# A change to a kernel

A Trainium2 kernel in Tile for eight cores. Each change is traced through the code before it is run; then its result is given, and at the end why.

## The inputs

From the reference program:

~~~python
kernel_name = 'mk_prb_d2_jaxref_r8_509bee'
~~~

The reference program's inputs, by name, type and shape, before any split over the cores:

~~~text
L0_attn_encodings: bfloat16 [32, 256, 128]
L0_attn_attn_W: bfloat16 [128, 384]
L0_attn_attn_b: bfloat16 [384]
L0_attn_out_W: bfloat16 [128, 128]
L0_attn_out_b: bfloat16 [128]
L0_ffn_Wg: bfloat16 [8, 128]
L0_ffn_W1: bfloat16 [8, 512, 128]
L0_ffn_b1: bfloat16 [8, 512]
L0_ffn_W2: bfloat16 [8, 128, 512]
L0_ffn_b2: bfloat16 [8, 128]
L1_attn_W_qkv: bfloat16 [384, 128]
L1_ffn_shared_up: bfloat16 [512, 128]
L1_ffn_shared_gate: bfloat16 [512, 128]
L1_ffn_shared_down: bfloat16 [128, 512]
L1_ffn_routed_up: bfloat16 [7, 512, 128]
L1_ffn_routed_gate: bfloat16 [7, 512, 128]
L1_ffn_routed_down: bfloat16 [7, 128, 512]
L1_ffn_router_w: bfloat16 [7, 128]
~~~

## The kernel

This version passes the check below. Parts that the changes do not touch are left out, as marked.

~~~python
import concourse.bass as bass
import concourse.tile as tile
from concourse import mybir
from concourse.kernels.custom_comms.mesh import tile_mesh_allgather_device
F32 = mybir.dt.float32
BF = mybir.dt.bfloat16
HF = mybir.dt.float16
I32 = mybir.dt.int32
ALU = mybir.AluOpType
AF = mybir.ActivationFunctionType
AX = mybir.AxisListType
ET = mybir.EngineType
# ... lines 13 to 15 left out
def kernel(tc, ins, outs):
    nc = tc.nc
    out = outs[0]
    PE, ACT, DVE, POOL, SP = nc.tensor, nc.scalar, nc.vector, nc.gpsimd, nc.sync
    with tc.tile_pool(name="cst", bufs=1) as cst, \
         tc.tile_pool(name="wk", bufs=1) as wk, \
         tc.tile_pool(name="rot", bufs=3) as rot, \
         tc.tile_pool(name="drm", bufs=1, space=bass.MemoryType.DRAM) as drm, \
         tc.tile_pool(name="psA", bufs=2, space=bass.MemoryType.PSUM) as psA, \
         tc.tile_pool(name="psB", bufs=2, space=bass.MemoryType.PSUM) as psB, \
         tc.tile_pool(name="psC", bufs=2, space=bass.MemoryType.PSUM) as psC, \
         tc.manual_schedule(engines={ET.PE, ET.Activation, ET.DVE, ET.Pool}):
        def pm(shape, dt=F32, name="m"):
            return psB.tile(shape, dt, name=name, tag="m")
        def pl(shape, dt=F32, name="s"):
            return psA.tile(shape, dt, name=name, tag="s")
        def pa(shape, dt=F32, name="acc"):
            return psC.tile(shape, dt, name=name, tag="acc")
        def sb(shape, dt, name, tag=""):
            return cst.tile(shape, dt, name=name, tag=tag or name)
        x_sb = sb([128, 8, 128], BF, "x_sb")
        xin = ins["L0_attn_encodings"].rearrange("b (p r) d -> p b (r d)", r=2)
        xv = x_sb[:].rearrange("p (b r) d -> p b (r d)", r=2)
        aw = sb([128, 384], BF, "aw")
        ab = sb([1, 384], BF, "ab")
        wg = sb([8, 128], BF, "wg")
# ... lines 42 to 44 left out
        SP.dma_start(out=ab[:], in_=ins["L0_attn_attn_b"][:].unsqueeze(0))
        SP.dma_start(out=xv[:, 2:4], in_=xin[:, 2:4])
        SP.dma_start(out=wg[:], in_=ins["L0_ffn_Wg"][:, :])
        ACT.preload_act_table_set("natural_log_exp_and_others")
        ow = sb([128, 128], BF, "ow")
        SP.dma_start(out=ow[:], in_=ins["L0_attn_out_W"][:, :])
        ob = sb([1, 128], BF, "ob")
        SP.dma_start(out=ob[:], in_=ins["L0_attn_out_b"][:].unsqueeze(0))
        b1n = sb([32, 128], BF, "b1n")
        SP.dma_start(out=b1n[:], in_=ins["L0_ffn_b1"].rearrange("e (c p) -> (e c) p", p=128))
# ... lines 55 to 65 left out
        wqkv1 = sb([128, 3, 128], BF, "wqkv1")
        SP.dma_start(out=wqkv1[:], in_=ins["L1_attn_W_qkv"].rearrange("(t p) d -> p t d", p=128))
        rw = sb([7, 128], BF, "rw")
        SP.dma_start(out=rw[:], in_=ins["L1_ffn_router_w"][:, :])
        SP.dma_start_transpose(out=gt[:, :, 3584:], in_=ins["L1_ffn_shared_gate"][:, :])
        SP.dma_start_transpose(out=ut[:, :, 3584:], in_=ins["L1_ffn_shared_up"][:, :])
        SP.dma_start_transpose(out=dt_[:, :, 896:], in_=ins["L1_ffn_shared_down"][:, :])
# ... lines 73 to 78 stand in the diff
        DVE.memset(vm[:], 0.0)
        ones = sb([1, 128], BF, "ones")
        DVE.memset(ones[:], 1.0)
        idf = sb([128, 128], F32, "idf")
        POOL.memset(idf[:], 1.0)
        POOL.affine_select(out=idf[:], in_=idf[:], compare_op=ALU.is_equal, fill=0.0, base=0,
                           pattern=[[-1, 128]], channel_multiplier=1)
        idh = sb([128, 128], HF, "idh")
        POOL.tensor_copy(idh[:], idf[:])
        mk = sb([128, 4], F32, "mk")
        mkb = sb([128, 4, 4], F32, "mkb")
        POOL.memset(mkb[:], 1.0)
        POOL.affine_select(out=mkb[:], in_=mkb[:], compare_op=ALU.is_ge, fill=0.0, base=0,
                           pattern=[[-32, 4], [-8, 4]], channel_multiplier=1)
        POOL.affine_select(out=mkb[:], in_=mkb[:], compare_op=ALU.is_ge, fill=0.0, base=7,
                           pattern=[[32, 4], [8, 4]], channel_multiplier=-1)
        POOL.tensor_tensor(mkb[:, 0:2, :], mkb[:, 0:2, :], mkb[:, 2:4, :], ALU.add)
# ... lines 96 to 100 left out
        ident = sb([128, 128], BF, "ident")
        utri = sb([128, 128], HF, "utri")
        iotas = sb([128, 64, 8], HF, "iotas")
        onesq = sb([128, 128], HF, "onesq")
# ... lines 105 to 107 left out
        def consts2():
            POOL.tensor_copy(ident[:], idf[:])
            POOL.memset(utri[:], 1.0)
            POOL.affine_select(out=utri[:], in_=utri[:], compare_op=ALU.is_gt, fill=0.0, base=0,
# ... lines 112 to 122 left out
        def vcopy(o, i):
            DVE.tensor_copy(o, i)
        def acopy(o, i):
            ACT.activation(o, i, AF.Copy)
        def ln_stats(src, cs, tag):
            n = len(cs)
            st = wk.tile([128, n, 6], F32, name=tag + "st")
            mv = wk.tile([128, n, 2], F32, name=tag + "mv")
            for i, c in enumerate(cs):
# ... lines 132 to 135 left out
        def ln_apply(src, dst, cs, mv, rstd):
            for i, c in enumerate(cs):
                DVE.tensor_scalar(dst[:, c, :], src[:, c, :], mv[:, i, 0:1], rstd[:, i:i + 1],
                                  ALU.subtract, ALU.mult)
        class Route:
            def __init__(self, n, ne, tag, eps, gp):
                self.n, self.ne, self.tag, self.eps, self.gp = n, ne, tag, eps, gp
                self.mask = self.t([128, n, 8], "mask", HF)
                if ne < 8:
                    POOL.memset(self.mask[:], 0.0)
            def t(self, shape, name, dt=F32):
                return wk.tile(shape, dt, name=self.tag + name)
            def bc(self, a):
                return a.unsqueeze(2).to_broadcast([128, self.n, self.ne])
            def choose(self, lp, rstd):
                n, ne = self.n, self.ne
                lg = lp[:, :, 0:ne]
                m1 = self.t([128, n], "m1")
                DVE.reduce_max(m1[:], lg, axis=AX.X)
                d = self.t([128, n, ne], "d")
                DVE.tensor_tensor(d[:], lg, self.bc(m1[:]), ALU.subtract)
                t = self.t([128, n, ne], "t")
                DVE.tensor_scalar(t[:], d[:], 0.0, -1e35, ALU.is_ge, ALU.mult)
                DVE.tensor_tensor(t[:], t[:], d[:], ALU.add)
                m2 = self.t([128, n], "m2")
                DVE.reduce_max(m2[:], t[:], axis=AX.X)
                DVE.tensor_tensor(self.mask[:, :, 0:ne], d[:], self.bc(m2[:]), ALU.is_ge)
                self.dr = self.t([128, n, ne], "dr")
                DVE.tensor_tensor(self.dr[:], d[:], self.bc(rstd), ALU.mult)
            def rank(self):
                n = self.n
                mflat = self.mask[:].rearrange("p c e -> p (c e)")
                self.rp = pm([128, 2, n * 8], name="rp")
                PE.matmul(self.rp[:, 0, :], utri[:], mflat, start=True, stop=True)
                PE.matmul(self.rp[:, 1, :], onesq[:], mflat, start=True, stop=True)
            def slots(self):
                n, gp = self.n, self.gp
                DVE.scalar_tensor_tensor(gp[:, :, 8:16], self.mask[:], 1000.0,
                                         self.rp[:, 0, :].rearrange("p (c e) -> p c e", e=8), ALU.mult, ALU.add)
                self.mx = self.t([128, 8], "mx")
                DVE.reduce_max(self.mx[:], self.rp[:, 1, :].rearrange("p (c e) -> p e c", e=8), axis=AX.X)
            def spill(self):
                n, gp, mx = self.n, self.gp, self.mx
                DVE.tensor_tensor(mx[:], mx[:], etie[:], ALU.subtract)
                top = self.t([128, 1], "top")
                DVE.reduce_max(top[:], mx[:], axis=AX.X)
                self.hs = self.t([128, 8], "hs")
                DVE.tensor_scalar(self.hs[:], mx[:], top[:], None, ALU.is_ge)
                self.hb = self.hs[:].unsqueeze(1).to_broadcast([128, n, 8])
                v = self.t([128, n, 8], "v")
                DVE.tensor_tensor(v[:], gp[:, :, 8:16], self.hb, ALU.mult)
                p7 = self.t([128, n], "p7")
                DVE.reduce_sum(p7[:], v[:], axis=AX.X)
                DVE.tensor_scalar_add(gp[:, :, 15], p7[:], -64.0)
            def spill_index(self):
                ei = self.t([128, 8], "ei")
                DVE.tensor_tensor(ei[:], self.hs[:], etie[:], ALU.mult)
                es = self.t([128, 1], "es")
                DVE.reduce_sum(es[:], ei[:], axis=AX.X)
# ... lines 195 to 204 stand in the diff
                DVE.reduce_sum(s[:], D[:], axis=AX.X)
                if self.eps:
                    s2 = self.t([128, n], "s2")
                    DVE.reduce_sum(s2[:], E[:], axis=AX.X)
                    DVE.scalar_tensor_tensor(s[:], s2[:], self.eps, s[:], ALU.mult, ALU.add)
                r = self.t([128, n], "r")
                DVE.reciprocal(r[:], s[:])
                DVE.tensor_tensor(gp[:, :, 0:ne], D[:], self.bc(r[:]), ALU.mult)
                if ne < 8:
                    v = self.t([128, n, 7], "v2")
                    DVE.tensor_tensor(v[:], gp[:, :, 0:7], self.hs[:, 0:7].unsqueeze(1).to_broadcast([128, n, 7]), ALU.mult)
                    g7 = self.t([128, n], "g7")
                    DVE.reduce_sum(g7[:], v[:], axis=AX.X)
                    DVE.tensor_copy(gp[:, :, 7], g7[:])
# ... lines 219 to 240 stand in the diff
                    SP.dma_start(out=self.rep[64 * r:64 * r + 64, h], in_=src.unsqueeze(0).to_broadcast([64, 16, 256]))
            def scatter(self, e, h):
                DVE.scalar_tensor_tensor(self.PwT[:, e, 2 * h:2 * h + 2, :].rearrange("k b t -> k (b t)"),
                                         self.rep[:, h, 8 + e, :], scol[:], self.rep[:, h, e, :],
                                         ALU.is_equal, ALU.mult)
            def combine(self, o, b, e, y, bo, stop):
                for r in range(2):
                    PE.matmul(o[r][:, bo, :], self.PwT[64 * r:64 * r + 64, e, b, :], y[64 * r:64 * r + 64, :],
                              start=False, stop=stop, skip_group_check=True)
        xn = sb([128, 8, 128], HF, "xn")
        xT = sb([128, 4, 128, 2], HF, "xT")
        xTf = xT[:].rearrange("d b p r -> d (b p r)")
        xsT = sb([128, 8, 128], BF, "xsT")
        wq = sb([128, 3, 128], BF, "wq")
        qT = sb([128, 1024], HF, "qT", "qT")
        km = [sb([128, 1024], HF, f"km{j}") for j in range(4)]
        bcol = sb([128, 2], F32, "bcol")
        bvb = sb([128, 1], BF, "bvb")
        rs0 = sb([128, 8], F32, "rs0")
        awr = aw[:].rearrange("k (h t d) -> k t h d", t=3, d=8)
# ... lines 261 to 276 stand in the diff
                POOL.tensor_copy(abp[:, i, :].rearrange("o (h d) -> o h d", d=8),
                                 ab[:].rearrange("o (h t d) -> o t h d", t=3, d=8)[:, t, :, :])
            bp = pm([128, 512], name="bp")
            for i in range(2):
                PE.matmul(bp[:, i:i + 1], abp[:, i, :], ones[:, 0:1], start=True, stop=True)
            DVE.tensor_copy(bcol[:, 0:2], bp[:, 0:2])
# ... lines 283 to 307 stand in the diff
        aTf = aT[:].rearrange("d b p r -> d (b p r)")
        units = [(b, j, g2) for b in range(4) for j in range(4) for g2 in range(2)]
        ops = {}
        dmax = sb([128, 4], F32, "dmax")
        def qk(u):
            b, j, g2 = units[u]
            q0 = b * 256
            S = pl([128, 2, 512], name="S")
            for gi in range(2):
                rs = slice(32 * (g2 * 2 + gi), 32 * (g2 * 2 + gi) + 32)
                PE.matmul(S[:, gi, 0:128], km[j][rs, q0 + 128:q0 + 256], qT[rs, q0 + 128:q0 + 256],
                          start=True, stop=True)
            for gi in range(2):
                rs = slice(32 * (g2 * 2 + gi), 32 * (g2 * 2 + gi) + 32)
                PE.matmul(S[:, gi, 128:384], km[j][rs, q0:q0 + 128], qT[rs, q0:q0 + 256],
                          start=True, stop=True)
            Pt = Pts[u % 6]
            ACT.activation(Pt[:], S[:, :, 0:384], AF.Exp, scale=8.0 ** -0.5)
            dg = Pt[:, :, 0:256].rearrange("p g (b k) -> p g b k", k=128)
            POOL.affine_select(out=dg, in_=dg, compare_op=ALU.is_ge, fill=0.0, base=0,
                               pattern=[[0, 2], [0, 2], [1, 128]], channel_multiplier=-1)
        def pv(t):
            b, j, _ = units[2 * t]
            if b not in ops:
                ops[b] = pa([128, 2, 256], name="op")
            op = ops[b]
            for blk in range(2):
                for w in range(2):
                    for i in range(4):
                        Pt = Pts[(2 * t + i // 2) % 6][:, i % 2, :]
                        lhsT = vm[:, j, 2 * b + blk, i, :] if w == 0 else om[:, j, :]
                        o = op[32 * i:32 * i + 32, w, 0:256] if blk == 0 else op[32 * i:32 * i + 32, w, 128:256]
# ... lines 340 to 364 stand in the diff
        b1T = sb([128, 32], F32, "b1T")
        wvT = sb([128, 128], BF, "wvT")
        A1 = sb([128, 128], BF, "A1")
        crow = sb([1, 4, 128], BF, "crow")
        R = {}
        def centred(w, n, name):
# ... lines 371 to 390 stand in the diff
        def logits0():
            R["lp"] = pm([128, 8, 8], name="lp")
            for c in range(8):
# ... lines 394 to 447 stand in the diff
                m = 4 // (nb // 2)
                hp = pl([128, m, n], name="hp")
                for i in range(m):
                    hc = t * m + i
                    PE.matmul(hp[:, i, :], w1t[:, 0, e * 512 + hc * 128:e * 512 + hc * 128 + 128], xs,
                              start=True, stop=True)
                for i in range(m):
                    hc = t * m + i
                    ACT.activation(hT[e][:, hc, 0:n], hp[:, i, :], AF.Gelu, bias=b1T[:, e * 4 + hc:e * 4 + hc + 1])
                yield
        def y0(e, b0, nb):
            yp = pm([128, 4, 128], name="yp")
            if e not in ys:
                ys[e] = sb([128, 4, 128], HF, f"ys0_{e}", f"ys{e}")
            for b in range(nb):
# ... lines 463 to 469 stand in the diff
                o = pa([128, 4, 128], name="o0")
                o0.append(o)
                PE.matmul(o[:].rearrange("p a b -> p (a b)"), ones[:, 0:128], crow[:].rearrange("o a b -> o (a b)"),
                          start=True, stop=False, skip_group_check=True)
            for r in range(2):
                for b in range(4):
                    PE.matmul(o0[r][:, b, :], d0.gpT[:, b, :], b2p[:, r, :], start=False, stop=False,
                              skip_group_check=True)
            for r in range(2):
                for b in range(4):
                    PE.matmul(o0[r][:, b, :], aT[:, b, :, r], ow[:], start=False, stop=False, skip_group_check=True)
        def comb0(e, b0, nb):
            for b in range(b0, b0 + nb):
                d0.combine(o0, b, e, ys[e][:, b, :], b, e == 7)
        x1 = sb([128, 8, 128], F32, "x1")
        x1v = x1[:].rearrange("p (b r) d -> p b r d", r=2)
        xsv = x_sb[:].rearrange("p (b r) d -> p b r d", r=2)
        xm = sb([128, 8, 128], HF, "xm")
        xT1 = sb([128, 1024], HF, "xT1")
        qT1 = sb([128, 1024], HF, "qT1", "qT")
        v1 = sb([128, 8, 128], BF, "v1")
        gp1 = sb([128, 8, 16], HF, "gp1")
        d1 = Dispatch(gp1, xm, sb([128, 8, 512], HF, "xg1", "vm"), sb([128, 8, 4, 128], HF, "PwT1", "PwT"), "gpT1")
        pT = sb([128, 4, 2, 2, 128], BF, "pT")
        spilled = {}
        rts = [Route(4, 7, f"r1{h}", 1e-9, gp1[:, 4 * h:4 * h + 4, :]) for h in range(2)]
        wfull = {}
        def lead1(h):
# ... lines 498 to 505 stand in the diff
                PE.transpose(tpf[:, i, :], x1[:, c, :], idf[:])
            x1T = rot.tile([128, 4, 128], F32, name="x1T", bufs=1)
            acopy(x1T[:], tpf[:])
            mv = ln_stats(x1, cs, f"l1{h}")
            ve = wk.tile([128, 4], F32, name=f"l1ve{h}")
            DVE.tensor_scalar_add(ve[:], mv[:, :, 1], 1e-5)
# ... lines 512 to 551 stand in the diff
            ereg = SP.value_load(ex[0:1, 0:1], min_val=0, max_val=6)
            SP.dma_start(out=gx[:], in_=gt[:, 0, bass.ds(ereg * 512, 512)])
# ... lines 554 to 580 stand in the diff
                    for kb in range(2):
                        PE.transpose(tp[:, kb, qb, :], Pns[i][:, qb, kb * 128:(kb + 1) * 128], ident[:])
                acopy(pT[:, b, :, :, :], tp[:])
                yield
        def advance(g, n=1):
            for _ in range(n):
                if next(g, "end") == "end":
                    return False
            return True
        def drain(g):
# ... lines 591 to 629 stand in the diff
        def swiglu(g_, u_, rhs, dst, k):
            hp = pl([128, 2, 2, 256], name="hp1")
            for t, w in ((0, g_), (1, u_)):
                for i in range(2):
                    hc = 2 * k + i
                    PE.matmul(hp[:, t, i, :], w[:, hc * 128:hc * 128 + 128], rhs, start=True, stop=True)
            sg = rot.tile([128, 2, 256], BF, name="sg")
            ACT.activation(sg[:], hp[:, 0, :, :], AF.Silu)
            DVE.tensor_tensor(dst[:, 2 * k:2 * k + 2, :], sg[:], hp[:, 1, :, :], ALU.mult)
# ... lines 639 to 641 left out
        def y1(e, half):
            if e % 2 == 0:
                yp1[e // 2] = pm([128, 2, 2, 128], name="yp1")
                Y1[e // 2] = sb([128, 2, 2, 128], BF, f"ys1_{e // 2}_{half}", f"ys{e // 2 + 4 * half}")
            yp = yp1[e // 2]
            for bi in range(2):
                for hc in range(4):
                    PE.matmul(yp[:, e % 2, bi, :], hT[e][:, hc, bi * 128:(bi + 1) * 128],
                              dt_[:, hc, e * 128:(e + 1) * 128] if e < 7 else spilled[half][2][:, hc, :],
                              start=(hc == 0), stop=(hc == 3))
            if e % 2 == 1:
                acopy(Y1[e // 2][:], yp[:])
        def o1_base(half):
            o1[half] = [pa([128, 2, 128], name="o1") for r in range(2)]
            for r in range(2):
                o = o1[half][r]
                first = True
                for bi in range(2):
                    b = half * 2 + bi
                    for kb in range(2):
                        PE.matmul(o[:, bi, :], pT[:, b, kb, r, :], v1[:, 2 * b + kb, :], start=first, stop=False,
                                  skip_group_check=True)
                        first = False
                    for hc in range(4):
                        PE.matmul(o[:, bi, :], hs[b][:, hc, r * 128:(r + 1) * 128],
                                  dt_[:, hc, 896:1024], start=False, stop=False, skip_group_check=True)
        def comb1(p, half):
            for i in range(2):
                for bi in range(2):
                    d1.combine(o1[half], half * 2 + bi, 2 * p + i, Y1[p][:, i, bi, :], bi, p == 3)
        def shared1(half):
            for b in (2 * half, 2 * half + 1):
                for k in range(2):
                    swiglu(gs, us, xT1[:, b * 256:(b + 1) * 256], hs[b], k)
                    yield
# ... lines 677 to 689 stand in the diff
                    if k == 1 and e >= 4 and e % 2 == 0:
                        comb1(e // 2 - 2, half)
                    yield
            y1(7, half)
            d1.scatter(6, half)
            d1.scatter(7, half)
            comb1(2, half)
            comb1(3, half)
        def finish1(half):
            bs = slice(half * 2, half * 2 + 2)
            for r in range(2):
                DVE.tensor_tensor(minev[:, bs, r, :], o1[half][r][:], x1v[:, bs, r, :], ALU.add)
            hv = slice(half * 4, half * 4 + 4)
            tile_mesh_allgather_device(tc, every[:, half], mine[:, hv, :].rearrange("p c d -> p (c d)"),
                                       "R p f -> S p R f", replica_groups=GROUP)
            for r in range(8):
                SP.dma_start(out=ov[:, r, 2 * half:2 * half + 2, :],
# ... lines 707 to 720 stand in the diff
        for _ in experts1(1):
            pass
        finish1(1)
~~~

## The check

Each version is built for the chip and then run in the instruction-level simulator with its race detector on. The run must end, and the outputs must be finite and agree with the reference within bounds. A version can fail by a data race, a semaphore race, a deadlock, NaN or inf, wrong values, a read of memory that it has not written, or a refusal by the build. The simulator fills memory that was never written with NaN and refuses most reads of bytes that still belong to an earlier tile. Tile gives a tile its slot at its first write; tiles of one tag take their slots in the order in which the code first writes them, while other ready work may be reordered; a deadlock over slots is found when the kernel is built. The race detector takes semaphore waits and drains, with what follows from them, as order. Queue order serves between TensorE's matmuls and transposes, except in the row-tile case below; on another engine it does not order a compute instruction's write after an earlier compute instruction's read, whatever the distance. It also counts as data races, when nothing orders them, two engines on one PSUM bank and 32-partition quadrant, reads included; two matmuls from different row tiles of one tiling mode into one bank and quadrant; and two Pool instructions in which different Q7 cores both read or both write the same 16 partitions, the cores being counted from each operand's start partition. A wait on an engine's compute instruction covers its earlier compute instructions. Most reads of SBUF or PSUM bytes last written under another tensor's name are refused, padding included.

## Change 1, to the kernel above

~~~diff
--- before.py
+++ after.py
@@ -73,6 +73,12 @@
         SP.dma_start_transpose(out=gt[:, :, 0:3584], in_=ins["L1_ffn_routed_gate"].rearrange("e h d -> (e h) d"))
         SP.dma_start_transpose(out=ut[:, :, 0:3584], in_=ins["L1_ffn_routed_up"].rearrange("e h d -> (e h) d"))
         SP.dma_start_transpose(out=dt_[:, :, 0:896], in_=ins["L1_ffn_routed_down"].rearrange("e d h -> (e d) h"))
+        wz = sb([128, 512], BF, "wz")
+        DVE.memset(wz[:], 0.0)
+        def warm(n):
+            wp = pl([128, 512], name="wp")
+            for _ in range(n):
+                PE.matmul(wp[:], wz[:, 0:128], wz[:], start=True, stop=True)
         epsc = sb([128, 1], F32, "epsc")
         DVE.memset(epsc[:], 1e-5)
         vm = sb([128, 4, 8, 4, 32], HF, "vm")
@@ -195,10 +201,12 @@
                 ex = self.t([128, 1], "ex", I32)
                 DVE.tensor_scalar_mul(ex[:], es[:], 64.0)
                 return ex
+            def expw(self):
+                self.E = self.t([128, self.n, self.ne], "E")
+                ACT.activation(self.E[:], self.dr[:], AF.Exp)
             def weights(self):
                 n, ne, gp = self.n, self.ne, self.gp
-                E = self.t([128, n, ne], "E")
-                ACT.activation(E[:], self.dr[:], AF.Exp)
+                E = self.E
                 D = self.t([128, n, ne], "D")
                 DVE.tensor_tensor(D[:], self.mask[:, :, 0:ne], E[:], ALU.mult)
                 s = self.t([128, n], "s")
@@ -219,22 +227,29 @@
         class Dispatch:
             def __init__(self, gp, xn, xgT, PwT, name):
                 self.gp, self.xn, self.xgT, self.PwT = gp, xn, xgT, PwT
+                self.P, self.g, self.tp = {}, {}, {}
                 self.gpT = sb([32, 4, 128], HF, name)
                 self.rows_d = drm.tile([2, 32, 2, 128], HF, name=name + "d")
                 self.rep = sb([128, 2, 16, 256], HF, name + "r", "reps")
-            def gather(self, c, evac):
+            def build(self, c):
                 P = rot.tile([128, 64, 8], HF, name="P", bufs=3)
+                self.P[c] = P
                 pb = self.gp[:, c, 8:16].unsqueeze(1).to_broadcast([128, 64, 8])
                 DVE.tensor_tensor(P[:], iotas[:], pb, ALU.is_equal)
+            def gather(self, c):
                 gp = pm([128, 512], name="gp")
-                PE.matmul(gp[:], self.xn[:, c, :], P[:].rearrange("p s e -> p (s e)"), start=True, stop=True)
-                evac(self.xgT[:, :, c * 64:(c + 1) * 64], gp[:].rearrange("p (s e) -> p e s", e=8))
+                self.g[c] = gp
+                PE.matmul(gp[:], self.xn[:, c, :], self.P[c][:].rearrange("p s e -> p (s e)"), start=True, stop=True)
+            def evac(self, c, eng):
+                eng(self.xgT[:, :, c * 64:(c + 1) * 64], self.g[c][:].rearrange("p (s e) -> p e s", e=8))
             def rows(self, h):
                 tp = pm([32, 2, 128], HF, name="tpg")
                 for i in range(2):
                     b = 2 * h + i
                     PE.transpose(tp[:, i, :], self.gp[:, 2 * b:2 * b + 2, :].rearrange("p c v -> p (c v)"), idh[:])
-                DVE.tensor_copy(self.gpT[:, 2 * h:2 * h + 2, :], tp[:])
+                self.tp[h] = tp
+            def rows_out(self, h):
+                DVE.tensor_copy(self.gpT[:, 2 * h:2 * h + 2, :], self.tp[h][:])
                 SP.dma_start(out=self.rows_d[h], in_=self.gpT[:, 2 * h:2 * h + 2, :])
                 for r in range(2):
                     src = self.rows_d[h, 16 * r:16 * r + 16].rearrange("v b t -> v (b t)")
@@ -261,16 +276,19 @@
         mv0 = {}
         def stats0(b):
             mv0[b] = ln_stats(x_sb, (2 * b, 2 * b + 1), f"l0{b}")
+        def rstd0(b):
             lnv = wk.tile([128, 2], F32, name=f"l0lv{b}")
             ACT.activation(lnv[:], mv0[b][:, :, 1], AF.Ln, bias=epsc[:])
             ACT.activation(rs0[:, 2 * b:2 * b + 2], lnv[:], AF.Exp, scale=-0.5)
         def apply0(b):
             ln_apply(x_sb, xn, (2 * b, 2 * b + 1), mv0[b], rs0[:, 2 * b:2 * b + 2])
-        def xT0(b, evac):
-            tp = pm([128, 2, 128], HF, name="tp")
+        T = {}
+        def xT0(b):
+            T["xT", b] = pm([128, 2, 128], HF, name="tp")
             for i in range(2):
-                PE.transpose(tp[:, i, :], xn[:, 2 * b + i, :], idh[:])
-            evac(xT[:, b, :, :].rearrange("d p r -> d r p"), tp[:])
+                PE.transpose(T["xT", b][:, i, :], xn[:, 2 * b + i, :], idh[:])
+        def xT0o(b, evac):
+            evac(xT[:, b, :, :].rearrange("d p r -> d r p"), T["xT", b][:])
         def bias_prep():
             abp = sb([1, 2, 128], BF, "abp")
             for i, t in enumerate((0, 2)):
@@ -283,25 +301,32 @@
             DVE.tensor_copy(bvb[:], bp[:, 1:2])
         def qk0(b):
             sl = slice(b * 256, (b + 1) * 256)
-            kp = pm([128, 256], name="kp")
-            PE.matmul(kp[:], wq[:, 1, :], xTf[:, sl], start=True, stop=True)
-            qp = pm([128, 256], name="qp")
-            PE.matmul(qp[:], wq[:, 0, :], xTf[:, sl], start=True, stop=True)
-            DVE.tensor_scalar_mul(km[0][:, sl], kp[:], mk[:, 0:1])
+            T["k", b] = pm([128, 256], name="kp")
+            PE.matmul(T["k", b][:], wq[:, 1, :], xTf[:, sl], start=True, stop=True)
+            T["q", b] = pm([128, 256], name="qp")
+            PE.matmul(T["q", b][:], wq[:, 0, :], xTf[:, sl], start=True, stop=True)
+        def qk0o(b):
+            sl = slice(b * 256, (b + 1) * 256)
+            kp, qp = T["k", b], T["q", b]
             if b == 0:
+                DVE.tensor_scalar_mul(km[0][:, sl], kp[:], mk[:, 0:1])
                 ACT.activation(qT[:, sl], qp[:], AF.Identity, bias=bcol[:, 0:1])
                 ACT.activation(km[2][:, sl], kp[:], AF.Copy, scale=mk[:, 2:3])
+                for j in (1, 3):
+                    DVE.tensor_scalar_mul(km[j][:, sl], kp[:], mk[:, j:j + 1])
             else:
+                kT = rot.tile([128, 256], HF, name="kT", bufs=1)
+                vcopy(kT[:], kp[:])
                 DVE.tensor_scalar_add(qT[:, sl], qp[:], bcol[:, 0:1])
-                DVE.tensor_scalar_mul(km[2][:, sl], kp[:], mk[:, 2:3])
-            for j in (1, 3):
-                DVE.tensor_scalar_mul(km[j][:, sl], kp[:], mk[:, j:j + 1])
+                for j in range(4):
+                    DVE.tensor_scalar_mul(km[j][:, sl], kT[:], mk[:, j:j + 1])
         def v0(b):
-            vp = pm([128, 2, 128], name="vp")
+            vp = T["v", b] = pm([128, 2, 128], name="vp")
             for i in range(2):
                 c = b * 2 + i
                 PE.matmul(vp[:, i, :], xTf[:, c * 128:(c + 1) * 128], wq[:, 2, :], start=True, stop=True)
-            vv = vp[:].rearrange("p c (i j d) -> p c i j d", j=4, d=8)
+        def v0o(b):
+            vv = T["v", b][:].rearrange("p c (i j d) -> p c i j d", j=4, d=8)
             for j in range(4):
                 DVE.tensor_copy(vm[:, j, b * 2:b * 2 + 2, :, 8 * j:8 * j + 8], vv[:, :, :, j, :])
         aT = sb([128, 4, 128, 2], HF, "aT")
@@ -340,25 +365,37 @@
                         PE.matmul(o, lhsT, Pt[:, 128:384] if blk == 0 else Pt[:, 0:128],
                                   start=(j == 0 and blk == 0 and w == 0), stop=(j == 3 and blk == 1),
                                   skip_group_check=True, tile_position=(0, 32 * i))
-        def att_out(b):
+        recs = {}
+        def att_rec(b):
             op = ops[b]
             lnd = rot.tile([128, 256], F32, name="lnd", bufs=2)
             ACT.activation(lnd[:], op[:, 1, :], AF.Ln)
             rec = rot.tile([128, 256], F32, name="rec", bufs=2)
             ACT.activation(rec[:], lnd[:], AF.Exp, scale=-1.0)
-            DVE.tensor_tensor(aTf[:, b * 256:(b + 1) * 256], op[:, 0, :], rec[:], ALU.mult)
+            recs[b] = lnd, rec
+        def att_out(b):
+            lnd, rec = recs[b]
+            DVE.tensor_tensor(aTf[:, b * 256:(b + 1) * 256], ops[b][:, 0, :], rec[:], ALU.mult)
             junk = rot.tile([128, 256], BF, name="junk", bufs=1)
             DVE.tensor_tensor_reduce(junk[:], lnd[:], lnd[:], 1.0, 0.0, ALU.mult, ALU.max, dmax[:, b:b + 1])
         for t in (1, 0, 2):
             POOL.tensor_copy(wq[:, t, :].rearrange("k (h d) -> k h d", d=8), awr[:, t, :, :])
         stats0(0)
+        rstd0(0)
+        DVE.tensor_tensor(mk[:], mkb[:, 0, :], mkb[:, 1, :], ALU.add)
         apply0(0)
-        xT0(0, acopy)
-        DVE.tensor_tensor(mk[:], mkb[:, 0, :], mkb[:, 1, :], ALU.add)
+        warm(8)
+        xT0(0)
+        xT0o(0, acopy)
+        warm(1)
         bias_prep()
         stats0(1)
+        qk0(0)
+        warm(2)
+        rstd0(1)
+        qk0o(0)
         apply0(1)
-        qk0(0)
+        v0(0)
         consts2()
         wgh = sb([128, 2, 8], HF, "wgh")
         rwT = sb([128, 8], F32, "rwT")
@@ -371,20 +408,21 @@
             sm = wk.tile([n, 1], F32, name=name + "sm")
             DVE.reduce_sum(sm[:], w[:], axis=AX.X)
             DVE.tensor_scalar_mul(sm[:], sm[:], -1.0 / 128.0)
-            wc = wk.tile([n, 128], F32, name=name + "wc")
-            DVE.tensor_scalar_add(wc[:], w[:], sm[:])
-            tw = pm([128, 8], name="tw")
-            PE.transpose(tw[:, 0:n], wc[:], idf[0:n, 0:n])
-            return tw
-        def prep0():
-            tw = centred(wg, 8, "wg")
+            T[name] = wk.tile([n, 128], F32, name=name + "wc")
+            DVE.tensor_scalar_add(T[name][:], w[:], sm[:])
+        def centredT(n, name):
+            T[name + "T"] = pm([128, 8], name="tw")
+            PE.transpose(T[name + "T"][:, 0:n], T[name][:], idf[0:n, 0:n])
+        def prep0o():
+            tw = T["wgT"]
             DVE.tensor_copy(wgh[:, 0, :], tw[:])
             DVE.tensor_tensor(wgh[:, 1, :], tw[:], wgh[:, 0, :], ALU.subtract)
         def xsT0(h):
-            tp = pm([128, 4, 128], BF, name="tpx")
+            T["xs", h] = pm([128, 4, 128], BF, name="tpx")
             for i in range(4):
-                PE.transpose(tp[:, i, :], x_sb[:, 4 * h + i, :], ident[:])
-            DVE.tensor_copy(xsT[:, 4 * h:4 * h + 4, :], tp[:])
+                PE.transpose(T["xs", h][:, i, :], x_sb[:, 4 * h + i, :], ident[:])
+        def xsT0o(h):
+            DVE.tensor_copy(xsT[:, 4 * h:4 * h + 4, :], T["xs", h][:])
         gp0 = sb([128, 8, 16], HF, "gp0")
         r0 = Route(8, 8, "r0", None, gp0)
         d0 = Dispatch(gp0, xn, sb([128, 8, 512], HF, "xg0"), sb([128, 8, 4, 128], HF, "PwT0", "PwT"), "gpT0")
@@ -394,54 +432,59 @@
                 for w in range(2):
                     PE.matmul(R["lp"][:, c, :], xsT[:, c, :], wgh[:, w, :], start=(w == 0), stop=(w == 1))
         def prep1():
-            tw = pm([128, 512], BF, name="tw")
-            PE.transpose(tw[:, 16:48], b1n[:], ident[0:32, 0:32])
-            DVE.tensor_copy(b1T[:], tw[:, 16:48])
-            bp = pm([128, 512], name="bp")
-            PE.matmul(bp[0:1, 128:256], bvb[:], ow[:], start=True, stop=True)
-            DVE.tensor_tensor(crow[:], bp[0:1, 128:256].unsqueeze(1).to_broadcast([1, 4, 128]),
+            T["b1"] = pm([128, 512], BF, name="tw")
+            PE.transpose(T["b1"][:, 16:48], b1n[:], ident[0:32, 0:32])
+            T["cr"] = pm([128, 512], name="bp")
+            PE.matmul(T["cr"][0:1, 128:256], bvb[:], ow[:], start=True, stop=True)
+        def prep1o():
+            DVE.tensor_copy(b1T[:], T["b1"][:, 16:48])
+            DVE.tensor_tensor(crow[:], T["cr"][0:1, 128:256].unsqueeze(1).to_broadcast([1, 4, 128]),
                               ob[:].unsqueeze(1).to_broadcast([1, 4, 128]), ALU.add)
         def prep2():
-            tw = pm([128, 128], BF, name="tw")
-            PE.transpose(tw[:], wqkv1[:, 2, :], idb)
-            DVE.tensor_copy(wvT[:], tw[:])
-            ap_ = pm([128, 512], name="ap_")
-            PE.matmul(ap_[:, 0:128], wqkv1[:, 0, :], wqkv1[:, 1, :], start=True, stop=True)
-            DVE.tensor_copy(A1[:], ap_[:, 0:128])
-        def prep3():
-            tw = centred(rw, 7, "rw")
-            DVE.tensor_copy(rwT[:, 0:7], tw[:, 0:7])
-        idb = ident[:]
-        fill = {
-            0: [lambda: v0(0)], 1: [lambda: xT0(1, vcopy)], 2: [lambda: qk0(1)], 3: [lambda: v0(1)],
-            4: [prep0, lambda: stats0(2), lambda: apply0(2)], 5: [lambda: xsT0(0), lambda: stats0(3)],
-            6: [lambda: xT0(2, vcopy)], 7: [lambda: qk0(2)], 8: [lambda: v0(2), lambda: xsT0(1)],
-            9: [logits0, lambda: r0.choose(R["lp"], rs0[:])], 10: [lambda: apply0(3)],
-            11: [r0.rank, r0.slots], 12: [r0.weights], 13: [lambda: xT0(3, vcopy)],
-            14: [lambda: qk0(3), lambda: d0.rows(0)], 15: [lambda: v0(3), lambda: d0.rows(1)],
-            26: [prep1], 28: [prep2], 30: [prep3],
-        }
-        fill[9].insert(0, lambda: None)
+            T["wv"] = pm([128, 128], BF, name="tw")
+            PE.transpose(T["wv"][:], wqkv1[:, 2, :], ident[:])
+            T["A1"] = pm([128, 512], name="ap_")
+            PE.matmul(T["A1"][:, 0:128], wqkv1[:, 0, :], wqkv1[:, 1, :], start=True, stop=True)
+        def prep2o():
+            DVE.tensor_copy(wvT[:], T["wv"][:])
+            DVE.tensor_copy(A1[:], T["A1"][:, 0:128])
+        fill = {}
+        def at(u, f, *a):
+            fill.setdefault(u, []).append(lambda: f(*a))
+        at(0, v0o, 0)
+        at(0, xT0, 1), at(1, xT0o, 1, vcopy), at(2, qk0, 1), at(3, qk0o, 1), at(4, v0, 1), at(5, v0o, 1)
+        at(1, stats0, 2), at(2, rstd0, 2), at(4, apply0, 2), at(5, xT0, 2), at(6, xT0o, 2, vcopy)
+        at(7, qk0, 2), at(8, qk0o, 2), at(9, v0, 2), at(10, v0o, 2)
+        at(4, centred, wg, 8, "wg"), at(6, centredT, 8, "wg"), at(7, prep0o)
+        at(6, stats0, 3), at(7, rstd0, 3), at(9, apply0, 3)
+        at(6, xsT0, 0), at(7, xsT0o, 0), at(8, xsT0, 1), at(9, xsT0o, 1)
+        at(10, logits0), at(11, lambda: r0.choose(R["lp"], rs0[:])), at(12, r0.expw), at(13, r0.rank)
+        at(14, r0.slots), at(14, r0.weights)
+        at(12, xT0, 3), at(13, xT0o, 3, vcopy), at(15, qk0, 3), at(16, qk0o, 3), at(17, v0, 3), at(18, v0o, 3)
+        for h in range(2):
+            at(17 + h, d0.rows, h), at(18 + h, d0.rows_out, h)
         for c in range(8):
-            fill.setdefault(16 + 2 * c - (c > 5), []).append(lambda c=c: d0.gather(c, vcopy))
+            u = 15 + 3 * c // 2 + (c > 1)
+            at(u, d0.build, c), at(u + 2, d0.gather, c), at(u + 3, d0.evac, c, vcopy)
+        at(20, prep1), at(21, prep1o)
+        for b in range(4):
+            at(8 * b + 12, att_rec, b), at(8 * b + 14, att_out, b)
         for u in range(32):
             qk(u)
             if u % 2 == 1 and u >= 5:
                 pv(u // 2 - 2)
-                if (u // 2 - 2) % 4 == 3:
-                    att_out((u // 2 - 2) // 4)
             for f in fill.get(u, []):
                 f()
         pv(14)
         pv(15)
+        att_rec(3)
         att_out(3)
-        NF = 4
+        NF = 2
         xg0 = d0.xgT
         hT = {}
         ys = {}
-        halves = ((0, 4), (0, 2), (2, 2))
         def h0(e, b0, nb):
-            hT[e] = rot.tile([128, 4, 512], HF, name="hT", bufs=3)
+            hT[e] = rot.tile([128, 4, 512], HF, name="hT", bufs=4)
             n = nb * 128
             xs = xg0[:, e, b0 * 128:b0 * 128 + n]
             for t in range(nb // 2):
@@ -463,7 +506,9 @@
                 for hc in range(4):
                     PE.matmul(yp[:, b, :], hT[e][:, hc, b * 128:(b + 1) * 128], w2t[:, hc, e * 128:(e + 1) * 128],
                               start=(hc == 0), stop=(hc == 3))
-            vcopy(ys[e][:, b0:b0 + nb, :], yp[:, 0:nb, :])
+                if b % 2 == 1:
+                    vcopy(ys[e][:, b0 + b - 1:b0 + b + 1, :], yp[:, b - 1:b + 1, :])
+                yield
         o0 = []
         def o0_base():
             for r in range(2):
@@ -498,8 +543,11 @@
             cs = range(4 * h, 4 * h + 4)
             sl = slice(h * 512, (h + 1) * 512)
             bs = slice(2 * h, 2 * h + 2)
+            rt = rts[h]
+            gev = acopy if h == 1 else vcopy
             for r in range(2):
                 DVE.tensor_tensor(x1v[:, bs, r, :], o0[r][:, bs, :], xsv[:, bs, r, :], ALU.add)
+            yield
             yield
             tpf = pm([128, 4, 128], name="tpf")
             for i, c in enumerate(cs):
@@ -512,40 +560,86 @@
             rstd = wk.tile([128, 4], F32, name=f"l1rs{h}")
             POOL.tensor_tensor(rstd[:], ve[:], nhalf[:], ALU.pow)
             yield
+            yield
             lp = pm([128, 4, 8], name="lp1")
             for i in range(4):
                 PE.matmul(lp[:, i, 0:7], x1T[:, i, :], rwT[:, 0:7], start=True, stop=True)
+            yield
+            rt.choose(lp, rstd[:])
+            yield
             ln_apply(x1, xm, cs, mv, rstd)
             yield
+            rt.rank()
+            yield
+            rt.slots()
+            rt.spill()
+            d1.build(cs[0])
             tp = pm([128, 512], HF, name="tp")
             for i, c in enumerate(cs):
                 PE.transpose(tp[:, i * 128:(i + 1) * 128], xm[:, c, :], idh[:])
             acopy(xT1[:, sl], tp[:])
-            rt = rts[h]
-            rt.choose(lp, rstd[:])
-            yield
-            rt.rank()
-            rt.slots()
-            rt.spill()
-            yield
+            yield
+            yield
+            d1.build(cs[1])
             qp = pm([128, 512], name="qp1")
             PE.matmul(qp[:], A1[:], xT1[:, sl], start=True, stop=True)
             ACT.activation(qT1[:, sl], qp[:], AF.Copy, scale=128.0 ** -0.5)
             yield
-            for c in cs:
-                d1.gather(c, acopy)
-                yield
+            d1.gather(cs[0])
+            d1.build(cs[2])
+            yield
+            d1.evac(cs[0], gev)
+            d1.gather(cs[1])
+            yield
+            d1.build(cs[3])
+            d1.evac(cs[1], gev)
+            d1.gather(cs[2])
+            yield
+            d1.evac(cs[2], gev)
+            d1.gather(cs[3])
+            yield
+            d1.evac(cs[3], gev)
             vp = pm([128, 4, 128], name="vp1")
             for i, c in enumerate(cs):
                 PE.matmul(vp[:, i, :], xT1[:, c * 128:(c + 1) * 128], wvT[:], start=True, stop=True)
             acopy(v1[:, 4 * h:4 * h + 4, :], vp[:])
-            yield
+            Ss, nms = [], []
+            for b in (2 * h, 2 * h + 1):
+                yield
+                S = pm([128, 2, 256], name="S1")
+                for qb in range(2):
+                    PE.matmul(S[:, qb, :], qT1[:, b * 256 + qb * 128: b * 256 + qb * 128 + 128],
+                              xT1[:, b * 256:(b + 1) * 256], start=True, stop=True)
+                nm = rot.tile([128, 2], F32, name="nm")
+                DVE.tensor_reduce(nm[:], S[:], op=ALU.max, axis=AX.X, negate=True)
+                Ss.append(S), nms.append(nm)
+            R["S"] = Ss, nms
         def soft1(h):
             rt = rts[h]
             ex = rt.spill_index()
+            Ss, nms = R["S"]
+            rt.expw()
+            Pfs, sms, Pns = [], [], []
+            for i in range(2):
+                Pf = rot.tile([128, 2, 256], BF, name="Pf", bufs=2)
+                sm = rot.tile([128, 2], F32, name="sm")
+                for qb in range(2):
+                    ACT.activation(Pf[:, qb, :], Ss[i][:, qb, :], AF.Exp, bias=nms[i][:, qb:qb + 1],
+                                   accum_out=sm[:, qb:qb + 1])
+                Pfs.append(Pf), sms.append(sm)
+            ACT.preload_act_table_set("silu_and_others")
             rt.weights()
+            for i in range(2):
+                rc = rot.tile([128, 2], F32, name="rc")
+                DVE.reciprocal(rc[:], sms[i][:])
+                Pn = rot.tile([128, 2, 256], BF, name="Pn", bufs=2)
+                Pns.append(Pn)
+                for qb in range(2):
+                    DVE.tensor_scalar_mul(Pn[:, qb, :], Pfs[i][:, qb, :], rc[:, qb:qb + 1])
+            yield
             yield
             d1.rows(h)
+            d1.rows_out(h)
             gx = rot.tile([128, 512], BF, name="gx", bufs=2)
             ux = rot.tile([128, 512], BF, name="ux", bufs=2)
             dx = rot.tile([128, 4, 128], BF, name="dx", bufs=2)
@@ -554,27 +648,7 @@
             SP.dma_start(out=ux[:], in_=ut[:, 0, bass.ds(ereg * 512, 512)])
             SP.dma_start(out=dx[:], in_=dt_[:, :, bass.ds(ereg * 128, 128)])
             spilled[h] = gx, ux, dx
-            Pns = []
-            for b in (2 * h, 2 * h + 1):
-                S = pm([128, 2, 256], name="S1")
-                for qb in range(2):
-                    PE.matmul(S[:, qb, :], qT1[:, b * 256 + qb * 128: b * 256 + qb * 128 + 128],
-                              xT1[:, b * 256:(b + 1) * 256], start=True, stop=True)
-                nm = rot.tile([128, 2], F32, name="nm")
-                DVE.tensor_reduce(nm[:], S[:], op=ALU.max, axis=AX.X, negate=True)
-                Pf = rot.tile([128, 2, 256], BF, name="Pf", bufs=2)
-                sm = rot.tile([128, 2], F32, name="sm")
-                for qb in range(2):
-                    ACT.activation(Pf[:, qb, :], S[:, qb, :], AF.Exp, bias=nm[:, qb:qb + 1],
-                                   accum_out=sm[:, qb:qb + 1])
-                rc = rot.tile([128, 2], F32, name="rc")
-                DVE.reciprocal(rc[:], sm[:])
-                Pn = rot.tile([128, 2, 256], BF, name="Pn", bufs=2)
-                Pns.append(Pn)
-                for qb in range(2):
-                    DVE.tensor_scalar_mul(Pn[:, qb, :], Pf[:, qb, :], rc[:, qb:qb + 1])
-                yield
-            R["soft"] = True
+            yield
             for i, b in enumerate((2 * h, 2 * h + 1)):
                 tp = pm([128, 2, 2, 128], BF, name="tps")
                 for qb in range(2):
@@ -591,39 +665,59 @@
             while advance(g):
                 pass
         items = [(e, 0, 4) for e in range(NF)] + [(e, b0, 2) for b0 in (0, 2) for e in range(NF, 8)]
+        last0 = items.index((7, 0, 2))
         done = []
         lead = None
+        def step():
+            if lead:
+                advance(lead)
+        def second(it):
+            for _ in y0(*it):
+                step()
+            done.append(it)
+        def combine_done(n):
+            for _ in range(n):
+                comb0(*done.pop(0))
+            step()
         for k, it in enumerate(items):
-            for t, _ in enumerate(h0(*it)):
-                if t == 0 and k >= 1:
-                    y0(*items[k - 1])
-                    done.append(items[k - 1])
-                    if items[k - 1][0] == 7:
-                        for d in done:
-                            comb0(*d)
-                        done = []
-                        lead = lead1(0)
-                if lead:
-                    advance(lead, 3)
+            ylist = [k - 2] if k - 2 <= last0 - 2 or k - 2 > last0 else []
+            if k == last0 + 1:
+                ylist = [last0 - 1, last0]
+            ylist = [y for y in ylist if y >= 0]
+            n = 0
+            for _ in h0(*it):
+                step()
+                if n < len(ylist) and k != last0 + 1:
+                    second(items[ylist[n]])
+                    n += 1
+            for y in ylist[n:]:
+                second(items[y])
             if k < 8:
                 d0.scatter(k, 0)
                 d0.scatter(k, 1)
             if k == 1:
                 o0_base()
-            if len(done) >= 3:
-                for d in done[:2]:
-                    comb0(*d)
-                done = done[2:]
-        y0(*items[-1])
-        for d in done + [items[-1]]:
-            comb0(*d)
+                prep2()
+                prep2o()
+                centred(rw, 7, "rw")
+            if k == 2:
+                centredT(7, "rw")
+                DVE.tensor_copy(rwT[:, 0:7], T["rwT"][:, 0:7])
+            if k == last0 + 1:
+                combine_done(len(done))
+                lead = lead1(0)
+            elif len(done) >= 3:
+                combine_done(2)
+        for it in items[-2:]:
+            second(it)
+        combine_done(len(done))
+        ACT.preload_act_table_set("exp_and_others")
         drain(lead)
-        ACT.preload_act_table_set("exp_and_others")
-        drain(soft1(0))
-        ACT.preload_act_table_set("silu_and_others")
+        soft = soft1(0)
+        advance(soft)
         hs = [sb([128, 4, 256], BF, f"hs{b}", f"km{b}") for b in range(4)]
         gs, us = gt[:, 0, 3584:4096], ut[:, 0, 3584:4096]
-        mine = sb([128, 8, 128], BF, "mine")
+        mine = sb([128, 8, 128], BF, "mine", "xsT")
         every = sb([128, 2, 8, 512], BF, "every")
         ov = out[:, :, :].rearrange("(r b) (p q) d -> p r b (q d)", r=8, q=2)
         minev = mine[:].rearrange("p (b r) d -> p b r d", r=2)
@@ -677,13 +771,13 @@
         def experts1(half):
             hsl = slice(half * 256, half * 256 + 256)
             for e in range(8):
-                hT[e] = rot.tile([128, 4, 256], BF, name="hT1", tag="hT", bufs=3)
+                hT[e] = rot.tile([128, 4, 256], BF, name="hT1", tag="hT", bufs=4)
                 g_, u_ = (gt[:, 0, e * 512:(e + 1) * 512], ut[:, 0, e * 512:(e + 1) * 512]) if e < 7 else spilled[half][:2]
                 for k in range(2):
                     swiglu(g_, u_, d1.xgT[:, e, hsl], hT[e], k)
                     if k == 0 and e >= 1:
                         y1(e - 1, half)
-                    if k == 1 and e == 1:
+                    if k == 1 and e == (1 if half else 3):
                         o1_base(half)
                     if k == 1 and e >= 2:
                         d1.scatter(e - 2, half)
@@ -707,14 +801,19 @@
                              in_=every[:, half, r, :].rearrange("p (b e) -> p b e", b=2))
         lead = lead1(1)
         for _ in shared1(0):
-            advance(lead, 2)
+            advance(soft)
+            advance(lead)
+        drain(soft)
+        drained = False
         for i, _ in enumerate(experts1(0)):
             advance(lead)
             if i == 12:
                 drain(lead)
                 ACT.preload_act_table_set("exp_and_others")
-                drain(soft1(1))
-                ACT.preload_act_table_set("silu_and_others")
+                soft = soft1(1)
+            if i >= 12:
+                advance(soft)
+        drain(soft)
         finish1(0)
         for _ in shared1(1):
             pass
~~~

### Trace

1. The hunks in order.
 - `wz` (128x512 bf16, 1 KiB) and `warm`: unread `wp` tiles in psA, tag "s".
 - `expw` is split from `weights`.
 - `Dispatch` is split into build/gather/evac and rows/rows_out; P tiles use rot.
 - `xT0`, `qk0` and `v0` get separate read halves held in `T`; new `kT` in rot, bufs=1.
 - `att_out` is split into `att_rec`/`att_out`.
 - The prelude is reordered; `centred`, prep and `xsT0` are split.
 - A new `fill` table is built by `at`.
 - `NF=2`, hT bufs 4, `y0` is a generator.
 - `lead1` gets more yields and now writes the S1 tiles; `soft1` reads them.
 - The layer-0 expert loop is rewritten; `mine` takes tag "xsT"; `o1_base` moves to e==3 for half 0; soft is interleaved.

2. `warm`. `wz` is memset whole by DVE before use. `wp[:]` is 512 fp32, one bank, inside the "s" slot of two banks (S is 2x512 fp32). The pools take 4+2+2 = 8 banks. `start=True` overwrites each time and nothing reads `wp`. The next S is written by PE, in queue order with it; its K=32 row tiles are in another tiling mode than the 128-row warm matmul. Legal.

3. Does splitting the write and read of "m" tiles deadlock with two slots? A third first write must wait for a read that the code places later, so every live set needs counting.
 - Prelude: xT(0) and `bp` are read at once; `kp`,`qp` are both read by `qk0o(0)`; vp(0) is left live.
 - u=0: `v0o(0)` frees, xT(1) is written. u=1 frees it. u=2 holds k,q; u=3 frees both. u=4 v; u=5 frees it and writes xT(2).
 - u=6: `xT0o(2)`, then wgT and xs(0): both slots held.
 - u=7, in list order: `qk0(2)`, `prep0o`, `rstd0(3)`, `xsT0o(0)`. So k(2) on PE waits for `prep0o`, and q(2) for `xsT0o(0)`, both later in the code but on DVE.

4. Does either DVE read depend on that stalled PE write? `prep0o` needs only the u=6 transpose; `xsT0o(0)` needs the u=6 transposes. DVE's earlier work, such as `apply0(2)` at u=4, needs ACT's `rstd0(2)` from u=2. No cycle: PE just stalls.

5. The rest of the table.
 - u=10 lp, read at 11. u=12 xT(3), u=13 rp then `xT0o(3)`, u=14 slots.
 - u=15 k,q(3), freed at 16.
 - u=17 writes v(3), tpg(0) and gp(0): three. gp(0) waits for `v0o(3)`, the first DVE fill of u=18, which needs only v(3).
 - u=18: `v0o(3)`, `rows_out(0)`, `rows(1)`, `evac(0)`, `gather(1)`: each write follows a release.
 - u=20 writes b1 and cr. u=21 lists `gather(2)` before `prep1o`, so it waits on a DVE copy of b1 that depends on PE work already issued.
 - Builds fall at 15,16,19,20,22,23,25,26, gathers two later, evacs one after that; never more than three P tiles.

6. Data order in that phase. `qk0o(1)`, `(2)`, `(3)` at u=3, 8, 16 precede units 8, 16, 24. `v0o(3)` at 18 precedes `pv(12)` at u=29. `att_rec(b)` at 8b+12 follows `pv(4b+3)` at 8b+11. b=3 would land at 36, outside the loop, but `att_rec(3)`/`att_out(3)` follow explicitly. ops[2] at u=21 needs ops[0], released by `att_out(0)` at 14; ops[3] at u=29 needs ops[1], released at 22. `kT` is fp16 and so is `km`; the masks are 0/1, so rounding agrees.

7. Expert loop with NF=2: 14 items, `last0`=7. y0 runs for items k-2 at k=2..7 (0..5), items 6,7 at k=8, none at k=9, 8..11 at k=10..13, then 12,13. Each once. hT[e] is overwritten at k=8 by e=2, whose item 2 was consumed at k=4. Four hT slots suffice: item k needs item k-4's slot, whose y0 ended by k-1 at the latest. Scatters e=0,1 precede the first `combine_done` at k=4; `o0_base` at k=1 precedes all combines.

8. The gravest suspicion: `lead1` leaves two S1 tiles live until `soft1`, filling the tag. Does any `yp` come after? The advances number: 1 x1 add, 3 tpf, 5 lp, 6 choose, 8 rank, 9 slots/tp, 11 qp, 12..15 gathers, 16 vp, 17 S for the first b, 18 S for the second.
 - Steps after `lead = lead1(0)`: k=9 gives 1; k=10 gives 2, then 3,4 in `second`; k=11 5..7; k=12 8..10 and 11 from `combine_done`; k=13 12..14; second(12) 15,16; second(13) 17,18.
 - So step 17 finds item 13's half-written yp plus the released vp: one slot for S. Then b=1 and its `vcopy` free yp, and step 18 takes that slot. No yp follows. The fit is exact, without slack, but it holds.

9. Mid steps with an unfinished yp: step 9 has yp and rp, and `rt.slots()` reads rp before tp is written; steps 13 and 15 evac before gathering. Two tiles at most. `vcopy` of yp halves against PE's next `b` in one bank is a same-bank pair, and Tile serialises such a pair within a tensor.

10. Second half. `shared1(0)` gives lead steps 1..4 and soft advances 2..5, so `pT` and `spilled[0]` exist before `experts1(0)`. There, at i, lead takes step 5+i. yp1 is held at i=2-3, 6-7, 10-11 and from 14. rp at i=3 plus yp1 is two; g0 at i=7 plus yp1 is two; at i=10 g2 plus yp1, then evac then gather3. At i=12 `y1(5)` has freed yp1 through `acopy`; steps 17 and 18 write both S tiles, and `advance(soft)` reads them at once. At i=14 yp1 plus tpg is two, and `rows_out` reads. Closed.

11. `soft1(1)` takes `R["S"]` at its first advance, after the drain, so it holds half 1's tiles. `o1_base(0)` at e=3 precedes `comb1(0)` at e=4; its psC slots come from o0, last read by `lead1(1)`'s first step. Exp runs after the exp set is preloaded, Silu after the silu set.

12. Names and space. `idb`, `halves` and `R["soft"]` have no visible reader left. `mine` is 2 KiB like xsT, whose last reader is `logits0`; it is written in `finish1` before the gather. Net growth is about 3.6 KiB; lines are left out, so no total can be formed.

13. No fault was found. The riskiest new access is the pair of S1 tiles filling tag "m"; `second(13)`'s last `vcopy` and the advance of `soft1(1)` at i=12 close it. The forecast is that the version passes, with a slot deadlock the main alternative.

Verdict before the run: it passes the check (chance of passing: 82 in 100).

### Result

The version passed the check.

## Why change 1 passed

A near version deadlocked:

~~~text
concourse.bass_interp.DeadlockException: Deadlock detected!
Tile yp_1103 (needed by I-1105, InstMatmult from kernel.py::507) is waiting for a slot of tag 'm' of pool 'psB' (bufs=2); all of that tag's slots are held by ap__1086, tw_1084.
If the tiles on a line above must be live at the same time, raise bufs= for their tag or give some of them another tag.
Core 0, ins I-1106, InstMatmult from kernel.py::507 deadlocked waiting for instruction I-1105, InstMatmult from kernel.py::507 to start in instruction I-1106
Core 0, ins I-1107, InstMatmult from kernel.py::507 deadlocked waiting for instruction I-1106, InstMatmult from kernel.py::507 to start in instruction I-1107
[cut]
~~~

From that version to this one:

~~~diff
--- before.py
+++ after.py
@@ -699,9 +699,8 @@
                 o0_base()
                 prep2()
+                prep2o()
                 centred(rw, 7, "rw")
             if k == 2:
-                prep2o()
                 centredT(7, "rw")
-            if k == 3:
                 DVE.tensor_copy(rwT[:, 0:7], T["rwT"][:, 0:7])
             if k == last0 + 1:
~~~

The tight place is the layer-0 expert loop at `k == 1`. `prep2()` writes two tiles of tag "m", `T["wv"]` (name `tw`) and `T["A1"]` (name `ap_`), and `pm` draws on `psB` with `bufs=2`, so both slots are taken. The next "m" tile is the `yp` of `second(items[0])`, inside `k == 2`'s `h0` loop.

This version calls `prep2o()` directly after `prep2()`. Its DVE copies of both tiles stand in the code before any `yp` and wait for none, so both slots come free.

The near version called `prep2o()` under `k == 2`, after that loop. Its message fits: `yp_1103` waits for tag 'm', held by `ap__1086` and `tw_1084`. The copies that would free them stand behind `y0`'s `vcopy` of the same `yp` on DVE, which is in the `manual_schedule` set. That half of the cycle is likely; the printed message shows only PE waiting. The limit of two slots comes from the code and the message. A late read alone is harmless if neither it nor anything ahead of it on its engine needs, directly or through another engine, the blocked tile or work queued behind the blocked write.

The `rwT` copy also moved up from `k == 3`. Its `tw` alone would have held one slot, leaving one for `yp`; that variant was not run.

On a chip. No chip run of this version is shown, and a pass in the simulator leaves that open.

The trace in hindsight. The forecast was right. One figure is slightly off: by the printed shapes the net growth in step 12 is 1,024 + 4,096 + 512 - 2,048 = 3,584 bytes per partition, which is 3.5 KiB and not 3.6; nothing turns on it. The rest holds: the fill-table positions, P builds, y0 schedule, 18 lead advances and the experts' slot counts recount as stated.

The trace never tested the place where the near version broke. Step 7 follows `o0_base`, scatters and y0 at `k` = 1 to 4 but omits `prep2()`, `prep2o()` and `centredT`, though step 3 had said every live set needs counting. Step 4 used the deciding test, whether the freeing read depends on the blocked write, but on `prep0o` and `xsT0o(0)`. Steps 8 and 13 named the S1 pair as riskiest; that fit is real, but not the near fault.

The pass settles the open slot doubts and the space sum left unformed in step 12.

To carry over. When a change separates PSUM writes from their reads under a tag with two slots, check at each pair of live tiles that the last read of one of them is issued before the next tile of the tag, or at least that neither that read nor any instruction ahead of it on its engine needs, directly or through another engine, the next tile or work queued behind its write. Include the one-off preparation calls placed inside a loop.
